# A change to a kernel

A Trainium2 kernel in raw Bass. Each change is traced through the code before it is run; then its result is given, and at the end why.

## The inputs

From the reference program:

~~~python
kernel_name = 'mk_gnn_ffn_d2_gnn_r8_d0b781'
~~~

The reference program's inputs, by name, type and shape:

~~~text
x: float32 [2500, 256]
src: int32 [80000]
dst: int32 [80000]
edge_type_8: int32 [80000]
L0_gnn_basis: float32 [4, 256, 256]
L0_gnn_comp: float32 [8, 4]
L0_gnn_loop_weight: float32 [256, 256]
L0_gnn_bias_param: float32 [256]
L0_ffn_attention_mask: float32 [8, 1, 1, 512]
L0_ffn_wr: float32 [256, 1]
L0_ffn_br: float32 [1]
L0_ffn_w1: float32 [256, 1024]
L0_ffn_b1: float32 [1024]
L0_ffn_w2: float32 [1024, 256]
L0_ffn_b2: float32 [256]
L1_gnn_g0: float32 [256]
L1_gnn_b0: float32 [256]
L1_gnn_W1a: float32 [256, 256]
L1_gnn_b1a: float32 [256]
L1_gnn_g1: float32 [256]
L1_gnn_bt1: float32 [256]
L1_gnn_W1b: float32 [256, 256]
L1_gnn_b1b: float32 [256]
L1_gnn_W2a: float32 [256, 256]
L1_gnn_b2a: float32 [256]
L1_gnn_g2: float32 [256]
L1_gnn_bt2: float32 [256]
L1_gnn_W2b: float32 [256, 256]
L1_gnn_b2b: float32 [256]
L1_ffn_sW1: float32 [256, 256]
L1_ffn_sb1: float32 [256]
L1_ffn_sW2: float32 [256, 128]
L1_ffn_sb2: float32 [128]
L1_ffn_sW3: float32 [128, 256]
L1_ffn_sb3: float32 [256]
L1_ffn_eW1: float32 [4, 256, 128]
L1_ffn_eb1: float32 [4, 128]
L1_ffn_eW2: float32 [4, 128, 64]
L1_ffn_eb2: float32 [4, 64]
L1_ffn_eW3: float32 [4, 64, 256]
L1_ffn_eb3: float32 [4, 256]
L1_ffn_gW: float32 [256, 4]
L1_ffn_gb: float32 [4]
~~~

## The kernel

This version passes the check below. Parts that the changes do not touch are left out, as marked.

~~~python
from contextlib import ExitStack
import concourse.bass as bass
from concourse import mybir
F32 = mybir.dt.float32
BF16 = mybir.dt.bfloat16
I32 = mybir.dt.int32
U16 = mybir.dt.uint16
ALU = mybir.AluOpType
ACT = mybir.ActivationFunctionType
AX = mybir.AxisListType.X
P = 128
N = 2500
D = 256
KD = D // P
E = 80000
TP = 125
NT = N // TP
TG = 4
G = NT // TG
GN = TP * TG
CH = E // P
CJ = CH // TP
U = 4
PRE = U
PAD = PRE + CH + 3 * U
R = 8
NB = 4
H = 1024
HM = H // P
KEEP = 1249
EPS = 1e-5
NE = 4
EH1, EH2 = 128, 64
FAR = 4096.0
EDGE_BANKS = (7, 0, 7)
SPREAD_BANKS = (((7, 0), (0, 0)), ((1, 0), (0, P)))
PARTS = 3
EXACT = 254.0
AB_ACT, AB_DVE = (0, 2, 4), (1, 3)
AB = 5
TB = 8
M3 = ((7, 5, 6), (2, 3, 4))
BLOCKS = [(0, 8), (8, 16), (16, 20)]
class Count:
    def __init__(self, sem):
        self.sem, self.base, self.k, self.reg, self.per = sem, 0, 0, None, 0
    def step(self, ins):
        ins.then_inc(self.sem, 1)
        self.k += 1
        return self.at(self.k)
    def at(self, k):
        return self.base + k if self.reg is None else self.reg * self.per + (self.base + k)
    def enter(self, reg, per):
        self.base, self.k, self.reg, self.per = self.base + self.k, 0, reg, per
    def leave(self, trips):
        assert self.k == self.per, (self.k, self.per)
        self.base, self.k, self.reg = self.base + trips * self.per, 0, None
def gnn_ffn_kernel(nc, a, out, h_table, x_table):
    with ExitStack() as ctx:
        def sb(name, shape, dt=F32):
            return ctx.enter_context(nc.sbuf_tensor(name, shape, dt))
        def sem(name):
            return ctx.enter_context(nc.semaphore(name))
        bank = [ctx.enter_context(nc.psum_tensor(f"bank{i}", [P, 512], F32)) for i in range(8)]
        bank16 = [b[:, :].bitcast(BF16) for b in bank]
        class Area:
            def __init__(self, name, words):
                self.t, self.words, self.n = sb(name, [P, words]), words, 0
            def take(self, words, parts=P, dt=None):
                v = self.t[0:parts, self.n:self.n + words]
                self.n += words
                assert self.n <= self.words, (self.n, self.words)
                return v if dt is None else v.bitcast(dt)
            def anew(self, at=0):
                self.n = at
                return self
        NH = N // 2
        X = sb("X", [TP, NT, D])
# ... lines 79 to 81 left out
        low = Area("low", 6500)
# ... lines 83 to 88 left out
        half = sb("half", [P, TG])
# ... lines 90 to 100 left out
        veps = sb("veps", [TP, TG])
        rstd = sb("rstd", [TP, NT])
# ... lines 103 to 136 left out
        nrm = low.anew(4100).take(TG * D, TP).rearrange("p (t d) -> p t d", t=TG)
# ... lines 138 to 142 left out
        onehot = mid.take(U * P).rearrange("p (u n) -> p u n", u=U)
        hot16 = mid.take(U * P // 2, P, BF16).rearrange("p (u n) -> p u n", u=U)
        hrow_of = mid.take(PAD, P, I32)
        agg = low.anew().take(NT * D, TP).rearrange("p (t d) -> p t d", t=NT)
        AT = adj.anew().take(NT * NH, TP, BF16).rearrange("p (t n) -> p t n", t=NT)
        at_flat = adj.anew().take(NT * NH, TP, BF16)
        XT = rows.anew().take(KD * N).rearrange("p (k n) -> p k n", k=KD)
        mid.anew()
        WB = mid.take(N)
        w1 = mid.take(KD * H).rearrange("p (k n) -> p k n", k=KD)
# ... lines 153 to 157 left out
        hT = low.take(HM * GN).rearrange("p (m n) -> p m n", m=HM)
        rank_tmp = [low.take(NH, TP, BF16) for _ in range(2)]
        diag = hT[0:TP, 0:5, :].rearrange("p a n -> p (a n)")
        Y = rows.anew().take(NT * D, TP).rearrange("p (t d) -> p t d", t=NT)
        Ys = mid.anew().take(PARTS * NT * D // 2, TP, BF16).rearrange("p (t s d) -> p t s d", s=PARTS, t=NT)
        ZT = mid.anew(mid.words - KD * N).take(KD * N).rearrange("p (g k n) -> p g k n", g=G, k=KD)
# ... lines 164 to 194 left out
        dve_order = sem("dve_order")
        dve_passed, sp_passed, pool_passed = sem("dve_passed"), sem("sp_passed"), sem("pool_passed")
        edges_f, edges_t, edges_ev = sem("edges_f"), sem("edges_t"), sem("edges_ev")
        spread_ok, spread_bc, lohi_ok, lohi_t, rng_ok = (sem(n) for n in (
            "spread_ok", "spread_bc", "lohi_ok", "lohi_t", "rng_ok"))
        ln_var, ln_rstd, ln_nrm, ln_t, ln_ev, ln_kept = (sem(n) for n in (
            "ln_var", "ln_rstd", "ln_nrm", "ln_t", "ln_ev", "ln_kept"))
        early_cols = sem("early_cols")
        w0_ok, h_mm, h_act, h_dve, hst_free, h_stored, table_ok = (sem(n) for n in (
            "w0_ok", "h_mm", "h_act", "h_dve", "hst_free", "h_stored", "table_ok"))
# ... lines 205 to 207 left out
        tile_sum, tile_read, a_act, a_dve, over_ok, at_t, at_ev, at_ok = (sem(n) for n in (
            "tile_sum", "tile_read", "a_act", "a_dve", "over_ok", "at_t", "at_ev", "at_ok"))
# ... lines 210 to 215 left out
        f1, f1e, f2, f2e = sem("f1"), sem("f1e"), sem("f2"), sem("f2e")
# ... lines 217 to 223 left out
        LN = {"stage0": 0, "stage1": 1, "stage2": 2, "stage3": 3}
        @block.sync
        def _(sp):
            def node_dma(dst, src, lo, hi, s):
                sp.dma_start(dst(0, lo), src(0, lo)).then_inc(s, 16)
                sp.dma_start(dst(lo, hi), src(lo, hi)).then_inc(s, 16)
# ... lines 230 to 241 left out
            with sp.Fori(0, NT // 2) as g:
                for u in range(2):
                    sp.wait_ge(h_act, g * 4 + (2 * u + 4))
                    sp.sem_inc(sp_passed, 1)
                    sp.wait_ge(h_dve, g * 6 + (3 * u + 6))
                    sp.sem_inc(sp_passed, 1)
                    for lo, hi in ((0, 112), (112, TP)):
# ... lines 249 to 253 left out
            sp.wait_ge(at_ok, 1)
            sp.dma_start(w1, a["L0_ffn_w1"].rearrange("(k p) n -> p k n", p=P)).then_inc(ld_ffn, 16)
            sp.dma_start(w2, a["L0_ffn_w2"].rearrange("(k p) n -> p k n", p=P)).then_inc(ld_ffn, 16)
            sp.dma_start(b2_row, a["L0_ffn_b2"].unsqueeze(0)).then_inc(ld_ffn, 16)
            sp.wait_ge(f2e, 4 + NT)
            for i, name in enumerate(("L1_gnn_W1a", "L1_gnn_W1b", "L1_gnn_W2a", "L1_gnn_W2b")):
                sp.dma_start(gw[:, i, :, :], a[name].rearrange("(k p) n -> p k n", p=P)).then_inc(ld_gin, 16)
            for dst, name in ((b1b_row, "L1_gnn_b1b"), (b2b_row, "L1_gnn_b2b")):
# ... lines 262 to 294 left out
        def _(pool):
# ... lines 296 to 298 left out
            pool.memset(m_exact[:, :], -EXACT).then_inc(consts, 1)
            pool.memset(half[:, :], -0.5).then_inc(consts, 1)
            pool.memset(tri[:, :], 1.0).then_inc(consts, 1)
            pool.memset(earlier[:, :], 1.0).then_inc(consts, 1)
# ... lines 303 to 319 left out
                               in_=earlier[:, :].rearrange("p (t e j) -> p t e j", t=TG, e=NE),
                               compare_op=ALU.is_gt, fill=0.0, base=0,
                               pattern=[[0, TG], [1, NE], [-1, NE]], channel_multiplier=0).then_inc(consts, 1)
            def col(dst, name, **kw):
                pool.dma_start(dst, a[name].rearrange("(m p) -> p m", **kw)).then_inc(ld_small, 16)
            col(b1_col[:, :], "L0_ffn_b1", p=P)
            for i, name in enumerate(("L1_gnn_g0", "L1_gnn_b0", "L1_gnn_b1a", "L1_gnn_g1", "L1_gnn_bt1",
# ... lines 327 to 331 left out
            pool.dma_start(eb2_col[:, :], a["L1_ffn_eb2"].rearrange("e p -> p e")).then_inc(ld_small, 16)
            pool.dma_start(wr_col[:, :], a["L0_ffn_wr"].rearrange("(k p) o -> p (k o)", p=P)).then_inc(ld_small, 16)
            pool.dma_start(br_col[:, :], a["L0_ffn_br"].partition_broadcast(P)).then_inc(ld_small, 16)
            def ln_root(g, ln):
                pool.wait_ge(ln_var, g + (ln * G + 1))
                pool.tensor_tensor(rstd[:, bass.ds(g * TG, TG)], veps[:, :], half[0:TP, 0:TG], ALU.pow).then_inc(ln_rstd, 1)
            with pool.Fori(0, G) as g:
                ln_root(g, 0)
            sent = pool.alloc_register("sent")
            pool.reg_mov(sent, 0)
            pool.wait_ge(rng_ok, 1)
# ... lines 343 to 351 left out
                        pool.indirect_dma_start(msg[:, u, :], None, h_table,
                                                bass.IndirectOffsetOnAxis(slot[:, u:u + 1], 0)).then_inc(gathered[u], 16)
                    pool.reg_add(sent, sent, U)
            with pool.Fori(0, G) as g:
                ln_root(g, 1)
                pool.wait_ge(ln_nrm, g * TG + (1 * NT + TG))
                xg = X[:, bass.ds(g * TG, TG), :]
                pool.tensor_tensor(xg, xg, nrm, ALU.add).then_inc(ln_kept, 1)
            with pool.Fori(0, G) as g:
                ln_root(g, 2)
            pool.wait_ge(flag_ok, 1)
            inexact = pool.value_load(flag[0:1, 0:1], min_val=0, max_val=1)
            pool.reg_mov(sent, 0)
            for times in range(3):
                pool.wait_ge(bn_ve_ok, 1 + times)
                pool.tensor_tensor(bn_rs[:, :], bn_ve[:, :], half[:, 0:KD], ALU.pow).then_inc(bn_rs_ok, 1)
                if times == 2:
                    break
# ... lines 370 to 389 left out
        def _(dve):
            order = Count(dve_order)
            def link(ins):
                dve.wait_ge(dve_order, order.step(ins))
            def mean_of(g, j):
                return means[:, bass.ds(g * TG + j, 1)]
            def layernorm(g, ln):
                for j in range(TG):
                    s = order.step(nc.vector.bn_stats(stats[:, j, :], X[:, bass.ds(g * TG + j, 1), :].rearrange("p a d -> p (a d)")))
                dve.wait_ge(dve_order, s)
                dve.sem_inc(dve_passed, 1)
                for j in range(TG):
                    s = order.step(nc.vector.bn_aggr(mv[:, j, :], stats[:, j, :]))
                dve.wait_ge(dve_order, s)
                nc.vector.tensor_scalar(veps[:, :], mv[:, :, 1], EPS, None, ALU.add).then_inc(ln_var, 1)
                link(nc.vector.tensor_copy(means[:, bass.ds(g * TG, TG)], mv[:, :, 0]))
                dve.wait_ge(ln_rstd, g + (ln * G + 1))
                dve.wait_ge(ln_t, g + (ln * G + 1))
                if ln == 1:
                    dve.wait_ge(ln_kept, g + 1)
                for j in range(TG):
                    nc.vector.tensor_scalar(nrm[:, j, :], X[:, bass.ds(g * TG + j, 1), :].rearrange("p a d -> p (a d)"),
                                            mean_of(g, j), rstd[:, bass.ds(g * TG + j, 1)], ALU.subtract, ALU.mult).then_inc(ln_nrm, 1)
            LN_STEPS = 2 * TG + 1
            dve.wait_ge(ld_x0, 32)
            layernorm(0, 0)
            dve.wait_ge(ld_w0, 64)
            for r2 in range(0, R, 2):
                for b in range(NB):
                    for r in (r2, r2 + 1):
# ... lines 420 to 423 left out
                        else:
                            dve.wait_ge(dve_order, order.at(order.k - 1))
                            order.step(nc.vector.scalar_tensor_tensor(out=w, in0=basis[:, b, :, :], scalar=c, in1=w,
                                                                      op0=ALU.mult, op1=ALU.add))
                dve.wait_ge(dve_order, order.at(order.k))
                dve.sem_inc(w0_ok, 1)
            def prepare_edges():
# ... lines 431 to 446 left out
            def edge_columns(i):
                dve.wait_ge(edges_t, max(i + 1, 2))
                dst = (src_of, hrow_of, dst_of)[i]
                v = dst[:, PRE:PRE + CH].rearrange("p (q j) -> p j q", j=CJ)
                nc.vector.tensor_copy(v[:, 0:4, :], bank[EDGE_BANKS[i]][:, 0:4 * TP].rearrange("p (j q) -> p j q", j=4)).then_inc(edges_ev, 1)
                nc.vector.tensor_copy(v[:, 4, :], bank[1][:, i * TP:(i + 1) * TP]).then_inc(edges_ev, 1)
# ... lines 453 to 465 left out
            def ranges():
                dve.wait_ge(lohi_t, 1)
                link(nc.vector.tensor_copy(lo_row, bank[0][0:1, 0:2 * NT]))
                firsts, ends, skips = (rng[:, i * NT:(i + 1) * NT] for i in range(3))
                link(nc.vector.tensor_tensor(skips, lo_row[:, 0:NT], lo_row[:, NT:2 * NT], ALU.subtract))
                link(nc.vector.tensor_scalar(skips, skips, U - 1, None, ALU.bitwise_and))
                order.step(nc.vector.tensor_scalar(ends, lo_row[:, NT:2 * NT], float(PRE), None, ALU.add))
                link(nc.vector.tensor_scalar(firsts, lo_row[:, 0:NT], float(PRE), None, ALU.add))
                nc.vector.tensor_tensor(firsts, firsts, skips, ALU.subtract).then_inc(rng_ok, 1)
            def stage0(g, more, after=()):
                for j in range(TG):
                    dve.wait_ge(hst_free, g * TG + (j + 1))
                    for b in (2, 3):
                        dve.wait_ge(h_mm, g * (5 * TG) + (5 * j + b + 1))
                        nc.vector.tensor_copy(hst[:, j % 2, b * 512:(b + 1) * 512], bank[2 + b][0:TP, :]).then_inc(h_dve, 1)
                    dve.wait_ge(h_mm, g * (5 * TG) + (5 * j + 5))
                    xt = X[:, bass.ds(g * TG + j, 1), :].rearrange("p a d -> p (a d)")
                    nc.vector.tensor_tensor(xt, xt, bank[6][0:TP, 0:D], ALU.add).then_inc(h_dve, 1)
                    if j == 0 and more:
                        layernorm(g + 1, 0)
# ... lines 486 to 496 left out
            made = dve.alloc_register("made")
            dve.reg_mov(made, 0)
            dve.wait_ge(rng_ok, 1)
            def hots(t, col, offset, rows_of=None):
                n = dve.snap(made, min_val=0, max_val=NT * PAD)
                for u in range(U):
                    c = col + (u + offset) % U
                    if u == U - 1 and rows_of is not None:
                        read_rows(rows_of)
                    dve.wait_ge(used, n + (u + 1))
                    nc.vector.tensor_copy(slot[:, u:u + 1], hrow_of[:, bass.ds(c, 1)]).then_inc(slot_ok, 1)
                    targets = node_no[:, bass.ds(t * TP, P)]
                    nc.vector.tensor_scalar(hot16[:, u, :], targets, dst_of[:, bass.ds(c, 1)], None, ALU.is_equal).then_inc(hot, 1)
                    nc.vector.tensor_scalar(hot_src[:, u, :], node_no[:, 0:N], src_of[:, bass.ds(c, 1)], None, ALU.is_equal).then_inc(hot, 1)
                    nc.vector.tensor_scalar(onehot[:, u, :], targets, dst_of[:, bass.ds(c, 1)], None, ALU.is_equal).then_inc(hot, 1)
                dve.reg_add(made, made, U)
            def read_rows(t):
                dve.wait_ge(tile_sum, t + 1)
                dve.wait_ge(at_t, t * len(BLOCKS) + 1)
                dve.wait_ge(over_ok, t + 1)
                for i in AB_DVE:
                    nc.vector.tensor_copy(abf[:, i * GN:(i + 1) * GN], bank[1 + i][0:TP, 0:GN]).then_inc(a_dve, 1)
            def hot_tile(t, before):
                first = dve.value_load(rng[0:1, bass.ds(t, 1)], min_val=1, max_val=PRE + CH - 1)
                end = dve.value_load(rng[0:1, bass.ds(t + NT, 1)], min_val=PRE + 1, max_val=PRE + CH + 2 * U)
                hots(t, first, U - 1, t - 1 if before else None)
                with dve.Fori(first + U, end, U) as c:
                    hots(t, c, 0)
            hot_tile(0, False)
            with dve.Fori(1, NT) as t:
                hot_tile(t, True)
            read_rows(NT - 1)
            dve.wait_ge(h_dve, 3 + 3 * NT)
            dve.wait_ge(tile_read, 1 + NT)
            link(nc.vector.tensor_tensor(X[:, :, :], X[:, :, :], agg, ALU.add))
            dve.wait_ge(at_ev, 2 + len(BLOCKS) * NT)
            step = N + TP
            own = at_flat[:, 0:(NT - 1) * step].rearrange("p (t q) -> p t q", q=step)[:, :, 0:TP]
            last = at_flat[:, (NT - 1) * step:NT * N]
            nc.vector.tensor_tensor(own, own, ident16[0:TP, 0:TP].unsqueeze(1).to_broadcast([TP, NT - 1, TP]), ALU.add).then_inc(at_ok, 1)
            nc.vector.tensor_tensor(last, last, ident16[0:TP, 0:TP], ALU.add).then_inc(at_ok, 1)
            dve.wait_ge(over_ok, 1 + NT)
            nc.vector.tensor_reduce(over_max[:, :], over[:, :], AX, ALU.max).then_inc(over_max_ok, 1)
# ... lines 540 to 544 left out
            dve.wait_ge(ld_small, 16 * 15)
            for k in range(KD):
                nc.vector.tensor_scalar(wr_rep[:, k, :], ones[:, :], wr_col[:, k:k + 1], None, ALU.mult).then_inc(wr_ok, 1)
            with dve.Fori(0, G) as g:
                order.enter(g, LN_STEPS)
                layernorm(g, 1)
            order.leave(G)
            dve.wait_ge(wb_ok, 1 + G)
            dve.wait_ge(ln_kept, 1 + G)
            wb_t = WB[0:TP, :].rearrange("p (t q) -> p t q", t=NT)
            diag_t = diag.rearrange("p (t q) -> p t q", t=NT)
            link(nc.vector.tensor_tensor(diag_t, wb_t, ident[0:TP, 0:TP].unsqueeze(1).to_broadcast([TP, NT, TP]), ALU.mult))
# ... lines 557 to 559 left out
            for t in range(NT):
                at, w = t * TP, wcol[:, t:t + 1]
                if t:
                    dve.wait_ge(dve_order, order.at(order.k - 2))
                    order.step(nc.vector.tensor_scalar(rank_tmp[0][:, 0:at], WB[0:TP, 0:at], w, None, ALU.is_ge, ALU.add,
                                                       accum_out=cnt[:, 0, t:t + 1]))
                    dve.wait_ge(dve_order, order.at(order.k - 2))
                order.step(nc.vector.tensor_scalar(rank_tmp[1][:, at:N], WB[0:TP, at:N], w, None, ALU.is_gt, ALU.add,
                                                   accum_out=cnt[:, 1, t:t + 1]))
                if t:
                    dve.wait_ge(dve_order, order.at(order.k - 2))
                s = order.step(nc.vector.scalar_tensor_tensor(out=rank_tri, in0=WB[0:TP, at:at + TP], scalar=w,
                                                              in1=tri[:, :], op0=ALU.is_equal, op1=ALU.mult,
                                                              accum_out=cnt[:, 2, t:t + 1]))
            dve.wait_ge(dve_order, s)
            link(nc.vector.tensor_tensor(rank[:, :], cnt[:, 0, :], cnt[:, 1, :], ALU.add))
            link(nc.vector.tensor_tensor(rank[:, :], rank[:, :], cnt[:, 2, :], ALU.add))
            link(nc.vector.scalar_tensor_tensor(out=gate_w[:, :], in0=rank[:, :], scalar=float(KEEP), in1=wcol[:, :],
                                                op0=ALU.is_lt, op1=ALU.mult))
            def first_ffn(g):
                for j in range(TG):
                    dve.wait_ge(f2, g * TG + (2 * (j // 2) + 2))
                    xt = X[:, bass.ds(g * TG + j, 1), :].rearrange("p a d -> p (a d)")
                    s = order.step(nc.vector.scalar_tensor_tensor(
                        out=xt, in0=bank[4 + j // 2][0:TP, j % 2 * D:(j % 2 + 1) * D],
                        scalar=gate_w[:, bass.ds(g * TG + j, 1)], in1=xt, op0=ALU.mult, op1=ALU.add))
                dve.wait_ge(dve_order, s)
                dve.sem_inc(f2e, TG)
                layernorm(g, 2)
            def bn_group(g):
                dve.wait_ge(ln_t, g + (2 * G + 2))
                for k in range(KD):
                    nc.vector.bn_stats(bn_st[:, k, bass.ds(g, 1), :].rearrange("p a s -> p (a s)"),
                                       bank[k][:, 0:GN]).then_inc(ln_ev, 1)
            first_ffn(0)
            with dve.Fori(1, G) as g:
                order.enter(g - 1, TG + LN_STEPS)
                bn_group(g - 1)
                first_ffn(g)
            order.leave(G - 1)
            bn_group(G - 1)
            def bn_affine(i_gamma, i_beta, times):
                for k in range(KD):
                    s = order.step(nc.vector.bn_aggr(bn_mv[:, k, :], bn_st[:, k, :, :].rearrange("p g s -> p (g s)")))
                dve.wait_ge(dve_order, s)
                nc.vector.tensor_scalar(bn_ve[:, :], bn_mv[:, :, 1], EPS, None, ALU.add).then_inc(bn_ve_ok, 1)
                dve.wait_ge(bn_rs_ok, times)
                link(nc.vector.tensor_tensor(bn_sc[:, :], bn_rs[:, :], gin_col[:, i_gamma, :], ALU.mult))
                link(nc.vector.tensor_tensor(bn_ms[:, :], bn_mv[:, :, 0], bn_sc[:, :], ALU.mult))
                link(nc.vector.tensor_tensor(bn_bi[:, :], gin_col[:, i_beta, :], bn_ms[:, :], ALU.subtract))
            dve.wait_ge(ln_ev, 2 * 2 * G + 2 * G)
            bn_affine(0, 1, 1)
            dve.wait_ge(ld_gin, 96)
# ... lines 613 to 617 left out
            def split(g, layer):
                n = 2 * G * layer
                ts = bass.ds(g * TG, TG)
                dve.wait_ge(split_a, g * 2 + (n + 1))
                nc.vector.tensor_tensor(res, Y[:, ts, :], Ys[:, ts, 0, :], ALU.subtract).then_inc(split_d, 1)
                dve.wait_ge(split_d, g * 2 + (n + 1))
                dve.wait_ge(split_a, g * 2 + (n + 2))
                nc.vector.tensor_tensor(Ys[:, ts, 2, :], res, Ys[:, ts, 1, :], ALU.subtract).then_inc(split_d, 1)
# ... lines 626 to 686 left out
            def v3(i):
                return small[:, i, :].rearrange("p (t e) -> p t e", t=TG)
            def over_e(col):
                return col.unsqueeze(2).to_broadcast([TP, TG, NE])
# ... lines 691 to 737 left out
        def _(act):
            def ln_copy(g, ln, dst):
                act.wait_ge(ln_t, g + (ln * G + 2))
                for k in range(KD):
                    nc.scalar.activation(dst(k), bank[k][:, 0:GN], ACT.Copy).then_inc(ln_ev, 1)
            EARLY = (TG - 1) * TP
            def keep_early(g):
                act.wait_ge(ln_t, g + 2)
                for k in range(KD):
                    nc.scalar.activation(pT0[:, k, 0:EARLY], bank[k][:, 0:EARLY], ACT.Copy).then_inc(early_cols, 1)
            def keep_late(g):
                for k in range(KD):
                    nc.scalar.activation(pT0[:, k, EARLY:GN], bank[k][:, EARLY:GN], ACT.Copy).then_inc(ln_ev, 1)
            keep_early(0)
            keep_late(0)
            def stage0(g, more):
                for j in range(TG):
                    if j == TG - 1 and more:
                        keep_early(g + 1)
                    act.wait_ge(hst_free, g * TG + (j + 1))
                    for b in (0, 1):
                        act.wait_ge(h_mm, g * (5 * TG) + (5 * j + b + 1))
                        nc.scalar.activation(hst[:, j % 2, b * 512:(b + 1) * 512], bank[2 + b][0:TP, :], ACT.Copy).then_inc(h_act, 1)
                if more:
                    act.wait_ge(h_mm, g * (5 * TG) + 5 * TG)
                    keep_late(g + 1)
# ... lines 764 to 767 left out
            with act.Fori(0, NT) as t:
                act.wait_ge(tile_sum, t + 1)
                act.wait_ge(at_t, t * len(BLOCKS) + 1)
                act.wait_ge(over_ok, t + 1)
                for i in AB_ACT:
                    nc.scalar.activation(abf[:, i * GN:(i + 1) * GN], bank[1 + i][0:TP, 0:GN], ACT.Copy).then_inc(a_act, 1)
                    if i == 0:
                        nc.scalar.activation(agg[:, bass.ds(t, 1), :].rearrange("p a d -> p (a d)"), bank[0][0:TP, 0:D], ACT.Copy).then_inc(tile_read, 1)
                for b, (lo, hi) in enumerate(BLOCKS):
                    act.wait_ge(at_t, t * len(BLOCKS) + (b + 2))
                    nc.scalar.activation(AT[:, lo:hi, bass.ds(t * TP, TP)],
                                         bank16[6 + b % 2][0:TP, :].rearrange("p (s n) -> p s n", n=P)[:, 0:hi - lo, 0:TP],
                                         ACT.Copy).then_inc(at_ev, 1)
                act.wait_ge(a_act, t * 3 + 6)
                act.wait_ge(a_dve, t * 2 + 4)
# ... lines 783 to 789 left out
            with act.Fori(0, G) as g:
                act.wait_ge(diag_ok, 1)
                for m in range(HM):
                    act.wait_ge(f1, g * HM + (m + 1))
                    nc.scalar.activation(hT[:, m, :], bank[m % 4][:, 0:GN], ACT.Gelu_apprx_tanh,
                                         bias=b1_col[:, m:m + 1]).then_inc(f1e, 1)
            act.wait_ge(flag_ok, 1)
            inexact = act.value_load(flag[0:1, 0:1], min_val=0, max_val=1)
            def round_rows(g, layer):
                n = 2 * G * layer
                ts = bass.ds(g * TG, TG)
                if layer == 0:
                    act.wait_ge(y_ok, g * TG + TG)
                else:
                    act.wait_ge(c2e, g * TG + (TG + 2))
                nc.scalar.activation(Ys[:, ts, 0, :], Y[:, ts, :], ACT.Copy).then_inc(split_a, 1)
                act.wait_ge(split_d, g * 2 + (n + 1))
                nc.scalar.activation(Ys[:, ts, 1, :], res, ACT.Copy).then_inc(split_a, 1)
            with act.Fori(0, G) as g:
                round_rows(g, 0)
# ... lines 810 to 831 left out
                def activate(g):
                    for h in range(2):
                        act.wait_ge(c2, g * TG + (layer * NT + 2 * h + 2))
                        for k in range(KD):
                            half_z = ZT[:, bass.ds(g, 1), k, h * GN // 2:(h + 1) * GN // 2].rearrange("p a n -> p (a n)")
                            nc.scalar.activation(zs[:, h, k, :], half_z, ACT.Relu,
                                                 bias=bn_bi[:, k:k + 1], scale=bn_sc[:, k:k + 1]).then_inc(zs_ok, 1)
# ... lines 839 to 871 left out
        def _(pe):
# ... lines 873 to 880 left out
            pe.sem_inc(hst_free, 2)
            pe.sem_inc(tile_read, 1)
            pe.sem_inc(f1e, 4)
            pe.sem_inc(f2e, 4)
            pe.sem_inc(c1e, KD)
            pe.sem_inc(c2e, 2)
            pe.sem_inc(a_act, 3)
# ... lines 888 to 892 left out
            pe.sem_inc(m1e, 2)
            pe.sem_inc(o_ok, 2)
            pe.sem_inc(ln_t, 1)
            pe.sem_inc(ln_kept, 1)
            pe.sem_inc(wb_ok, 1)
            def ln_transposes(g, ln, ev_before):
                pe.wait_ge(ln_nrm, g * TG + (ln * NT + TG))
                if ev_before is not None:
                    pe.wait_ge(ln_ev, ev_before)
                for k in range(KD):
                    for j in range(TG):
                        last = nc.tensor.transpose(bank[k][:, j * TP:(j + 1) * TP], nrm[:, j, k * P:(k + 1) * P], ident[0:TP, 0:TP])
                last.then_inc(ln_t, 1)
            def edge_columns(i):
                pe.wait_ge(edges_f, 1)
                pe.wait_ge(ln_ev, 2 * KD)
                if i == 2:
                    pe.wait_ge(edges_ev, 4)
                for j in range(CJ):
                    dst = bank[EDGE_BANKS[i]][:, j * TP:(j + 1) * TP] if j < CJ - 1 else bank[1][:, i * TP:(i + 1) * TP]
                    last = nc.tensor.transpose(dst, edge_f[:, i, j * P:(j + 1) * P], ident[0:TP, 0:TP])
                last.then_inc(edges_t, 1)
            def spread_limits():
                pe.wait_ge(edges_ev, 6)
                pe.wait_ge(ln_ev, G * KD)
                pe.wait_ge(spread_ok, 2)
                for i in range(2):
                    for (b, at), lo, hi in zip(SPREAD_BANKS[i], (0, 512), (512, CH)):
                        last = mm(bank[b][0:NT, at:at + hi - lo], ones[0:TP, 0:NT], spread[:, i, lo:hi], start=True, stop=True)
                last.then_inc(spread_bc, 1)
            def limits_to_row():
                pe.wait_ge(lohi_ok, 1)
                for i in range(2):
                    last = mm(bank[0][0:1, i * NT:(i + 1) * NT], lohi[:, i:i + 1], ident[0:NT, 0:NT], start=True, stop=True)
                last.then_inc(lohi_t, 1)
# ... lines 928 to 979 left out
            def counters():
                return (pe.snap(summed, min_val=1, max_val=4 * NT * PAD),
                        pe.snap(landed, min_val=16, max_val=4 * 16 * NT * PAD))
            def count_round():
                pe.reg_add(summed, summed, U)
                pe.reg_add(landed, landed, 16)
            def transpose_rows(t, banks):
                pe.wait_ge(a_act, t * 3 + 6)
                pe.wait_ge(a_dve, t * 2 + 4)
                for b in banks:
                    lo, hi = BLOCKS[b]
                    pe.wait_ge(at_ev, t * len(BLOCKS) + (b + 1))
                    for s in range(lo, hi):
                        last = nc.tensor.transpose(bank16[6 + b % 2][0:TP, (s - lo) * P:(s - lo) * P + TP],
                                                   abf[:, s * TP:(s + 1) * TP], ident16[0:TP, 0:TP])
                    last.then_inc(at_t, 1)
# ... lines 996 to 1011 left out
                def whole_round():
                    n, l = counters()
                    for u in range(U):
                        chunk(t, u, n, l)
                    count_round()
# ... lines 1017 to 1029 left out
            pe.wait_ge(at_ev, 2 + len(BLOCKS) * NT)
            mm(bank[7][0:1, 0:1], over_max[:, :], ones[0:TP, 0:1], start=True, stop=True).then_inc(over_mm, 1)
            pe.wait_ge(flag_ok, 1)
            inexact = pe.value_load(flag[0:1, 0:1], min_val=0, max_val=1)
# ... lines 1034 to 1036 left out
            with pe.Fori(0, G) as g:
                ln_transposes(g, 1, g * KD + KD * G)
                pe.wait_ge(ln_ev, g * KD + (KD * G + KD))
                pe.wait_ge(wb_ok, g + 1)
                for k in range(KD):
                    last = mm(bank[2][:, 0:GN], wr_rep[:, k, :], XT[:, k, bass.ds(g * GN, GN)], start=(k == 0), stop=(k == KD - 1))
                last.then_inc(wb_mm, 1)
            pe.wait_ge(wb_ok, 1 + G)
            pe.wait_ge(ld_ffn, 48)
            pe.wait_ge(ld_small, 16 * 15)
            def first_ffn(g, before):
                if before:
                    pe.wait_ge(ln_ev, g * KD + (2 * KD * G - KD))
                for m in range(HM):
                    pe.wait_ge(f1e, g * HM + (m + 1))
                    for k in range(KD):
                        last = mm(bank[m % 4][:, 0:GN], w1[:, k, m * P:(m + 1) * P], XT[:, k, bass.ds(g * GN, GN)],
                                  start=(k == 0), stop=(k == KD - 1))
                    last.then_inc(f1, 1)
                pe.wait_ge(f1e, g * HM + (HM + 4))
                if before:
                    ln_transposes(g - 1, 2, None)
                for j in range(TG):
                    pe.wait_ge(f2e, g * TG + (2 * (j // 2) + 2))
                    o = bank[4 + j // 2][0:TP, j % 2 * D:(j % 2 + 1) * D]
                    for m in range(HM):
                        mm(o, hT[:, m, j * TP:(j + 1) * TP], w2[:, m, :], start=(m == 0), stop=False)
                    mm(o, ones[0:1, 0:TP], b2_row, start=False, stop=True).then_inc(f2, 1)
            first_ffn(0, False)
            with pe.Fori(1, G) as g:
                first_ffn(g, True)
            ln_transposes(G - 1, 2, 3 * KD * G - KD)
            pe.wait_ge(bn_ok, 4)
            for q in range(4):
# ... lines 1071 to 1073 left out
            for layer in range(2):
                def few_round(new):
                    n = pe.snap(summed, min_val=1, max_val=4 * NT * PAD)
                    l = pe.snap(landed, min_val=16, max_val=4 * 16 * NT * PAD)
                    for u in range(U):
                        pe.wait_ge(few_made, n + u)
                        pe.wait_ge(few_landed[u], l)
                        mm(bank[0][:, 0:D], few_hot[:, u, :], few_msg[:, u, :], start=new and u == 0, stop=True,
                           skip_group_check=True).then_inc(few_used, 1)
                    pe.reg_add(summed, summed, U)
                    pe.reg_add(landed, landed, 16)
                with pe.If(inexact > 0):
                    pe.wait_ge(ln_ev, 3 * KD * G)
                    with pe.Fori(0, NT) as t:
                        first = pe.value_load(rng[0:1, bass.ds(t, 1)], min_val=1, max_val=PRE + CH - 1)
# ... lines 1089 to 1189 left out
GATE_STEPS = 15
_INS = ["x", "src", "dst", "edge_type_8", "L0_gnn_basis", "L0_gnn_comp", "L0_gnn_loop_weight", "L0_gnn_bias_param",
# ... lines 1192 to 1196 left out
def kernel(**inputs):
# ... lines 1198 to 1203 left out
    for name in _INS:
        v = _np.ascontiguousarray(inputs[name])
        arrays[f"in_{name}"] = v
        args[name] = nc.dram_tensor(f"in_{name}", v.shape, _mybir.dt.from_np(v.dtype), kind="ExternalInput").ap()
    out = nc.dram_tensor("out_dram", (N, D), _mybir.dt.float32, kind="ExternalOutput").ap()
    h_table = nc.dram_tensor("h_table", (N * R, D), _mybir.dt.float32, kind="Internal").ap()
    x_table = nc.dram_tensor("x_table", (N, D), _mybir.dt.float32, kind="Internal").ap()
# ... lines 1211 to 1214 left out
~~~

## The check

Each version is built for the chip and then run in the instruction-level simulator with its race detector on. The run must end, and the outputs must be finite and agree with the reference within bounds. A version can fail by a data race, a semaphore race, a deadlock, NaN or inf, wrong values, a read of memory that it has not written, or a refusal by the build. The simulator fills memory that was never written with NaN and refuses most reads of bytes that still belong to an earlier tile. The race detector takes semaphore waits and drains, with what follows from them, as order. Queue order serves between TensorE's matmuls and transposes, except in the row-tile case below; on another engine it does not order a compute instruction's write after an earlier compute instruction's read, whatever the distance. It also counts as data races, when nothing orders them, two engines on one PSUM bank and 32-partition quadrant, reads included; two matmuls from different row tiles of one tiling mode into one bank and quadrant; and two Pool instructions in which different Q7 cores both read or both write the same 16 partitions, the cores being counted from each operand's start partition. A wait on an engine's compute instruction covers its earlier compute instructions. Most reads of SBUF or PSUM bytes last written under another tensor's name are refused, padding included.

## Change 1, to the kernel above

~~~diff
--- before.py
+++ after.py
@@ -143,7 +143,6 @@
         onehot = mid.take(U * P).rearrange("p (u n) -> p u n", u=U)
         hot16 = mid.take(U * P // 2, P, BF16).rearrange("p (u n) -> p u n", u=U)
         hrow_of = mid.take(PAD, P, I32)
-        agg = low.anew().take(NT * D, TP).rearrange("p (t d) -> p t d", t=NT)
         AT = adj.anew().take(NT * NH, TP, BF16).rearrange("p (t n) -> p t n", t=NT)
         at_flat = adj.anew().take(NT * NH, TP, BF16)
         XT = rows.anew().take(KD * N).rearrange("p (k n) -> p k n", k=KD)
@@ -197,8 +196,8 @@
         edges_f, edges_t, edges_ev = sem("edges_f"), sem("edges_t"), sem("edges_ev")
         spread_ok, spread_bc, lohi_ok, lohi_t, rng_ok = (sem(n) for n in (
             "spread_ok", "spread_bc", "lohi_ok", "lohi_t", "rng_ok"))
-        ln_var, ln_rstd, ln_nrm, ln_t, ln_ev, ln_kept = (sem(n) for n in (
-            "ln_var", "ln_rstd", "ln_nrm", "ln_t", "ln_ev", "ln_kept"))
+        ln_var, ln_rstd, ln_nrm, ln_t, ln_ev = (sem(n) for n in (
+            "ln_var", "ln_rstd", "ln_nrm", "ln_t", "ln_ev"))
         early_cols = sem("early_cols")
         w0_ok, h_mm, h_act, h_dve, hst_free, h_stored, table_ok = (sem(n) for n in (
             "w0_ok", "h_mm", "h_act", "h_dve", "hst_free", "h_stored", "table_ok"))
@@ -255,7 +254,7 @@
             sp.dma_start(w1, a["L0_ffn_w1"].rearrange("(k p) n -> p k n", p=P)).then_inc(ld_ffn, 16)
             sp.dma_start(w2, a["L0_ffn_w2"].rearrange("(k p) n -> p k n", p=P)).then_inc(ld_ffn, 16)
             sp.dma_start(b2_row, a["L0_ffn_b2"].unsqueeze(0)).then_inc(ld_ffn, 16)
-            sp.wait_ge(f2e, 4 + NT)
+            sp.wait_ge(f2e, 8 + NT)
             for i, name in enumerate(("L1_gnn_W1a", "L1_gnn_W1b", "L1_gnn_W2a", "L1_gnn_W2b")):
                 sp.dma_start(gw[:, i, :, :], a[name].rearrange("(k p) n -> p k n", p=P)).then_inc(ld_gin, 16)
             for dst, name in ((b1b_row, "L1_gnn_b1b"), (b2b_row, "L1_gnn_b2b")):
@@ -320,6 +319,11 @@
                                in_=earlier[:, :].rearrange("p (t e j) -> p t e j", t=TG, e=NE),
                                compare_op=ALU.is_gt, fill=0.0, base=0,
                                pattern=[[0, TG], [1, NE], [-1, NE]], channel_multiplier=0).then_inc(consts, 1)
+            def ln_root(g, ln):
+                pool.wait_ge(ln_var, g + (ln * G + 1))
+                pool.tensor_tensor(rstd[:, bass.ds(g * TG, TG)], veps[:, :], half[0:TP, 0:TG], ALU.pow).then_inc(ln_rstd, 1)
+            with pool.Fori(0, G) as g:
+                ln_root(g, 0)
             def col(dst, name, **kw):
                 pool.dma_start(dst, a[name].rearrange("(m p) -> p m", **kw)).then_inc(ld_small, 16)
             col(b1_col[:, :], "L0_ffn_b1", p=P)
@@ -332,11 +336,6 @@
             pool.dma_start(eb2_col[:, :], a["L1_ffn_eb2"].rearrange("e p -> p e")).then_inc(ld_small, 16)
             pool.dma_start(wr_col[:, :], a["L0_ffn_wr"].rearrange("(k p) o -> p (k o)", p=P)).then_inc(ld_small, 16)
             pool.dma_start(br_col[:, :], a["L0_ffn_br"].partition_broadcast(P)).then_inc(ld_small, 16)
-            def ln_root(g, ln):
-                pool.wait_ge(ln_var, g + (ln * G + 1))
-                pool.tensor_tensor(rstd[:, bass.ds(g * TG, TG)], veps[:, :], half[0:TP, 0:TG], ALU.pow).then_inc(ln_rstd, 1)
-            with pool.Fori(0, G) as g:
-                ln_root(g, 0)
             sent = pool.alloc_register("sent")
             pool.reg_mov(sent, 0)
             pool.wait_ge(rng_ok, 1)
@@ -352,13 +351,9 @@
                         pool.indirect_dma_start(msg[:, u, :], None, h_table,
                                                 bass.IndirectOffsetOnAxis(slot[:, u:u + 1], 0)).then_inc(gathered[u], 16)
                     pool.reg_add(sent, sent, U)
-            with pool.Fori(0, G) as g:
-                ln_root(g, 1)
-                pool.wait_ge(ln_nrm, g * TG + (1 * NT + TG))
-                xg = X[:, bass.ds(g * TG, TG), :]
-                pool.tensor_tensor(xg, xg, nrm, ALU.add).then_inc(ln_kept, 1)
-            with pool.Fori(0, G) as g:
-                ln_root(g, 2)
+            for ln in (1, 2):
+                with pool.Fori(0, G) as g:
+                    ln_root(g, ln)
             pool.wait_ge(flag_ok, 1)
             inexact = pool.value_load(flag[0:1, 0:1], min_val=0, max_val=1)
             pool.reg_mov(sent, 0)
@@ -393,7 +388,7 @@
                 dve.wait_ge(dve_order, order.step(ins))
             def mean_of(g, j):
                 return means[:, bass.ds(g * TG + j, 1)]
-            def layernorm(g, ln):
+            def ln_stats(g, ln):
                 for j in range(TG):
                     s = order.step(nc.vector.bn_stats(stats[:, j, :], X[:, bass.ds(g * TG + j, 1), :].rearrange("p a d -> p (a d)")))
                 dve.wait_ge(dve_order, s)
@@ -401,15 +396,19 @@
                 for j in range(TG):
                     s = order.step(nc.vector.bn_aggr(mv[:, j, :], stats[:, j, :]))
                 dve.wait_ge(dve_order, s)
+                if ln == 1:
+                    dve.wait_ge(ln_rstd, g + ln * G)
                 nc.vector.tensor_scalar(veps[:, :], mv[:, :, 1], EPS, None, ALU.add).then_inc(ln_var, 1)
                 link(nc.vector.tensor_copy(means[:, bass.ds(g * TG, TG)], mv[:, :, 0]))
+            def ln_apply(g, ln):
                 dve.wait_ge(ln_rstd, g + (ln * G + 1))
                 dve.wait_ge(ln_t, g + (ln * G + 1))
-                if ln == 1:
-                    dve.wait_ge(ln_kept, g + 1)
                 for j in range(TG):
                     nc.vector.tensor_scalar(nrm[:, j, :], X[:, bass.ds(g * TG + j, 1), :].rearrange("p a d -> p (a d)"),
                                             mean_of(g, j), rstd[:, bass.ds(g * TG + j, 1)], ALU.subtract, ALU.mult).then_inc(ln_nrm, 1)
+            def layernorm(g, ln):
+                ln_stats(g, ln)
+                ln_apply(g, ln)
             LN_STEPS = 2 * TG + 1
             dve.wait_ge(ld_x0, 32)
             layernorm(0, 0)
@@ -497,6 +496,7 @@
             made = dve.alloc_register("made")
             dve.reg_mov(made, 0)
             dve.wait_ge(rng_ok, 1)
+            dve.wait_ge(h_dve, 3 + 3 * NT)
             def hots(t, col, offset, rows_of=None):
                 n = dve.snap(made, min_val=0, max_val=NT * PAD)
                 for u in range(U):
@@ -515,6 +515,9 @@
                 dve.wait_ge(at_t, t * len(BLOCKS) + 1)
                 dve.wait_ge(over_ok, t + 1)
                 for i in AB_DVE:
+                    if i == AB_DVE[1]:
+                        xt = X[:, bass.ds(t, 1), :].rearrange("p a d -> p (a d)")
+                        nc.vector.tensor_tensor(xt, xt, bank[0][0:TP, 0:D], ALU.add).then_inc(tile_read, 1)
                     nc.vector.tensor_copy(abf[:, i * GN:(i + 1) * GN], bank[1 + i][0:TP, 0:GN]).then_inc(a_dve, 1)
             def hot_tile(t, before):
                 first = dve.value_load(rng[0:1, bass.ds(t, 1)], min_val=1, max_val=PRE + CH - 1)
@@ -526,9 +529,7 @@
             with dve.Fori(1, NT) as t:
                 hot_tile(t, True)
             read_rows(NT - 1)
-            dve.wait_ge(h_dve, 3 + 3 * NT)
             dve.wait_ge(tile_read, 1 + NT)
-            link(nc.vector.tensor_tensor(X[:, :, :], X[:, :, :], agg, ALU.add))
             dve.wait_ge(at_ev, 2 + len(BLOCKS) * NT)
             step = N + TP
             own = at_flat[:, 0:(NT - 1) * step].rearrange("p (t q) -> p t q", q=step)[:, :, 0:TP]
@@ -545,12 +546,22 @@
             dve.wait_ge(ld_small, 16 * 15)
             for k in range(KD):
                 nc.vector.tensor_scalar(wr_rep[:, k, :], ones[:, :], wr_col[:, k:k + 1], None, ALU.mult).then_inc(wr_ok, 1)
-            with dve.Fori(0, G) as g:
-                order.enter(g, LN_STEPS)
-                layernorm(g, 1)
-            order.leave(G)
+            def normalise_rows(g):
+                ln_apply(g, 1)
+                dve.wait_ge(ln_nrm, g * TG + (NT + TG))
+                xg = X[:, bass.ds(g * TG, TG), :]
+                return order.step(nc.vector.tensor_tensor(xg, xg, nrm, ALU.add))
+            ln_stats(0, 1)
+            with dve.Fori(0, G - 1) as g:
+                order.enter(g, LN_STEPS + 1)
+                ln_stats(g + 1, 1)
+                normalise_rows(g)
+            order.leave(G - 1)
+            dve.wait_ge(dve_order, order.at(order.k))
+            x_complete = normalise_rows(G - 1)
             dve.wait_ge(wb_ok, 1 + G)
-            dve.wait_ge(ln_kept, 1 + G)
+            dve.wait_ge(dve_order, x_complete)
+            dve.wait_ge(ln_t, 1 + 2 * G)
             wb_t = WB[0:TP, :].rearrange("p (t q) -> p t q", t=NT)
             diag_t = diag.rearrange("p (t q) -> p t q", t=NT)
             link(nc.vector.tensor_tensor(diag_t, wb_t, ident[0:TP, 0:TP].unsqueeze(1).to_broadcast([TP, NT, TP]), ALU.mult))
@@ -576,12 +587,12 @@
             link(nc.vector.tensor_tensor(rank[:, :], rank[:, :], cnt[:, 2, :], ALU.add))
             link(nc.vector.scalar_tensor_tensor(out=gate_w[:, :], in0=rank[:, :], scalar=float(KEEP), in1=wcol[:, :],
                                                 op0=ALU.is_lt, op1=ALU.mult))
-            def first_ffn(g):
+            def first_ffn(g, odd):
                 for j in range(TG):
                     dve.wait_ge(f2, g * TG + (2 * (j // 2) + 2))
                     xt = X[:, bass.ds(g * TG + j, 1), :].rearrange("p a d -> p (a d)")
                     s = order.step(nc.vector.scalar_tensor_tensor(
-                        out=xt, in0=bank[4 + j // 2][0:TP, j % 2 * D:(j % 2 + 1) * D],
+                        out=xt, in0=bank[4 + 2 * odd + j // 2][0:TP, j % 2 * D:(j % 2 + 1) * D],
                         scalar=gate_w[:, bass.ds(g * TG + j, 1)], in1=xt, op0=ALU.mult, op1=ALU.add))
                 dve.wait_ge(dve_order, s)
                 dve.sem_inc(f2e, TG)
@@ -591,12 +602,13 @@
                 for k in range(KD):
                     nc.vector.bn_stats(bn_st[:, k, bass.ds(g, 1), :].rearrange("p a s -> p (a s)"),
                                        bank[k][:, 0:GN]).then_inc(ln_ev, 1)
-            first_ffn(0)
-            with dve.Fori(1, G) as g:
-                order.enter(g - 1, TG + LN_STEPS)
-                bn_group(g - 1)
-                first_ffn(g)
-            order.leave(G - 1)
+            first_ffn(0, 0)
+            with dve.Fori(0, (G - 1) // 2) as pair_no:
+                order.enter(pair_no, 2 * (TG + LN_STEPS))
+                for odd, g in ((1, pair_no * 2 + 1), (0, pair_no * 2 + 2)):
+                    bn_group(g - 1)
+                    first_ffn(g, odd)
+            order.leave((G - 1) // 2)
             bn_group(G - 1)
             def bn_affine(i_gamma, i_beta, times):
                 for k in range(KD):
@@ -771,8 +783,6 @@
                 act.wait_ge(over_ok, t + 1)
                 for i in AB_ACT:
                     nc.scalar.activation(abf[:, i * GN:(i + 1) * GN], bank[1 + i][0:TP, 0:GN], ACT.Copy).then_inc(a_act, 1)
-                    if i == 0:
-                        nc.scalar.activation(agg[:, bass.ds(t, 1), :].rearrange("p a d -> p (a d)"), bank[0][0:TP, 0:D], ACT.Copy).then_inc(tile_read, 1)
                 for b, (lo, hi) in enumerate(BLOCKS):
                     act.wait_ge(at_t, t * len(BLOCKS) + (b + 2))
                     nc.scalar.activation(AT[:, lo:hi, bass.ds(t * TP, TP)],
@@ -791,7 +801,7 @@
                 act.wait_ge(diag_ok, 1)
                 for m in range(HM):
                     act.wait_ge(f1, g * HM + (m + 1))
-                    nc.scalar.activation(hT[:, m, :], bank[m % 4][:, 0:GN], ACT.Gelu_apprx_tanh,
+                    nc.scalar.activation(hT[:, m, :], bank[(m + 2) % 4][:, 0:GN], ACT.Gelu_apprx_tanh,
                                          bias=b1_col[:, m:m + 1]).then_inc(f1e, 1)
             act.wait_ge(flag_ok, 1)
             inexact = act.value_load(flag[0:1, 0:1], min_val=0, max_val=1)
@@ -881,7 +891,7 @@
             pe.sem_inc(hst_free, 2)
             pe.sem_inc(tile_read, 1)
             pe.sem_inc(f1e, 4)
-            pe.sem_inc(f2e, 4)
+            pe.sem_inc(f2e, 8)
             pe.sem_inc(c1e, KD)
             pe.sem_inc(c2e, 2)
             pe.sem_inc(a_act, 3)
@@ -893,7 +903,6 @@
             pe.sem_inc(m1e, 2)
             pe.sem_inc(o_ok, 2)
             pe.sem_inc(ln_t, 1)
-            pe.sem_inc(ln_kept, 1)
             pe.sem_inc(wb_ok, 1)
             def ln_transposes(g, ln, ev_before):
                 pe.wait_ge(ln_nrm, g * TG + (ln * NT + TG))
@@ -1044,27 +1053,28 @@
             pe.wait_ge(wb_ok, 1 + G)
             pe.wait_ge(ld_ffn, 48)
             pe.wait_ge(ld_small, 16 * 15)
-            def first_ffn(g, before):
-                if before:
-                    pe.wait_ge(ln_ev, g * KD + (2 * KD * G - KD))
+            def first_ffn(g, odd, before):
                 for m in range(HM):
+                    if m == 2 and before:
+                        pe.wait_ge(ln_ev, g * KD + (2 * KD * G - KD))
                     pe.wait_ge(f1e, g * HM + (m + 1))
                     for k in range(KD):
-                        last = mm(bank[m % 4][:, 0:GN], w1[:, k, m * P:(m + 1) * P], XT[:, k, bass.ds(g * GN, GN)],
+                        last = mm(bank[(m + 2) % 4][:, 0:GN], w1[:, k, m * P:(m + 1) * P], XT[:, k, bass.ds(g * GN, GN)],
                                   start=(k == 0), stop=(k == KD - 1))
                     last.then_inc(f1, 1)
                 pe.wait_ge(f1e, g * HM + (HM + 4))
-                if before:
-                    ln_transposes(g - 1, 2, None)
                 for j in range(TG):
                     pe.wait_ge(f2e, g * TG + (2 * (j // 2) + 2))
-                    o = bank[4 + j // 2][0:TP, j % 2 * D:(j % 2 + 1) * D]
+                    o = bank[4 + 2 * odd + j // 2][0:TP, j % 2 * D:(j % 2 + 1) * D]
                     for m in range(HM):
                         mm(o, hT[:, m, j * TP:(j + 1) * TP], w2[:, m, :], start=(m == 0), stop=False)
                     mm(o, ones[0:1, 0:TP], b2_row, start=False, stop=True).then_inc(f2, 1)
-            first_ffn(0, False)
-            with pe.Fori(1, G) as g:
-                first_ffn(g, True)
+                if before:
+                    ln_transposes(g - 1, 2, None)
+            first_ffn(0, 0, False)
+            with pe.Fori(0, (G - 1) // 2) as pair_no:
+                first_ffn(pair_no * 2 + 1, 1, True)
+                first_ffn(pair_no * 2 + 2, 0, True)
             ln_transposes(G - 1, 2, 3 * KD * G - KD)
             pe.wait_ge(bn_ok, 4)
             for q in range(4):
~~~

### Trace

1. Hunks in order.
- The `agg` view is removed from Area `low`.
- Semaphore `ln_kept` is removed.
- SP waits `f2e` at `8 + NT`.
- Pool's `ln_root` loop for ln 0 moves ahead of the small-column DMAs; the ln 1 loop loses its X add.
- DVE `layernorm` splits into `ln_stats`/`ln_apply`, with a new `ln_rstd` wait for ln 1.
- The `h_dve` wait moves ahead of the hot loops.
- `read_rows` adds bank 0 into X and increments `tile_read`; the ACT copy into `agg` is removed, and so is the whole-X add.
- The ln 1 loop becomes software-pipelined, with the X add on DVE.
- The first FFN alternates banks 4,5 and 6,7. Its f1 banks rotate to `(m + 2) % 4`, the initial `f2e` is 8, `ln_transposes(g - 1, 2)` moves after the second matmuls, and loops run in pairs.

2. Area `low`. The removed line also reset `low.n`. Would `hT` now start elsewhere? `nrm` ends at 4100 + 1024 = 5124. `hT` takes 8*500 = 4000, and two `rank_tmp` take 1250 each: 6500 in all, exactly `low.words`. Under the old line `low.n` was 5120 before these takes, which would have failed the assertion at 9120. So a reset must stand in the left-out lines between `agg` and `hT`, and `hT` still starts at 0. `nrm` at 4100..5124 overlaps `rank_tmp`, not `hT`.

3. Pool's move. The ln 0 loop waits `ln_var` 1..5, which DVE gives during stage 0. Do those steps need `ld_small`? The printed waits on `ld_small` are DVE's `16 * 15` after the hot loops and PE's before the first FFN; both come after stage 0. The count of 15 DMAs is unchanged. `half` is written by a memset before the selects, as previously; DMAs that formerly stood between carried no completion wait for it in the printed text. The lines that order the memset (303 to 319) are left out, but they lie before both positions.

4. `tile_read` and bank 0. PE preloads 1; DVE adds one per tile, ending at 21 = `1 + NT`. The add reads `bank[0][0:TP, 0:D]` after `tile_sum >= t + 1`, `at_t` and `over_ok`, the same waits ACT had. One PSUM input and one SBUF input, fp32 out to SBUF: legal for VectorE.
Does PE deadlock waiting for `tile_read`? The body of `tile` is partly left out. For tile t, DVE reaches `read_rows(t - 1)` at u = 3, after `used` waits n+1, n+2, n+3, and before n+4. All n chunks of earlier tiles are consumed by PE without anything of tile t, so a preload of U = 4 (the depth of the hot buffers, its line left out) passes these. `read_rows(t - 1)` then waits for nothing of tile t. PE's tile t already depended on that same `read_rows` through `a_dve` in `transpose_rows`. No cycle appears.

5. Other users of bank 0 that relied on ACT having read it. PE's `wait_ge(at_ev, 2 + len(BLOCKS) * NT)` formerly covered the ACT copy. Now ACT's last `at_ev` needs the transposes, which need `a_dve >= 19*2 + 4 = 42`, the copy for i = 3 of the last tile. The X add is issued immediately before that copy (`if i == AB_DVE[1]`), and a wait on an engine's compute instruction covers its earlier compute instructions. The chain still covers bank 0.

6. X in `read_rows`. Stage 0 writes X on DVE with `h_dve`; 3 per tile, preload 3, gives 63 = `3 + 3 * NT`. The wait now precedes the hot loops. Can it hang? The increments are DVE's own stage 0 instructions; the calls fall in left-out lines before `made`. Each tile adds its own X slice once. `tile_read >= 21` then orders all adds before `ln_stats(0, 1)` reads X.

7. ln 1 pipeline. `ln_stats(0,1)` waits `ln_rstd >= 5`: the five ln 0 roots. Iteration 0: `ln_stats(1,1)` waits 6, meaning Pool has read `veps` of group 0; Pool needs only `ln_var` 6, already given. Then `ln_apply(0,1)` waits `ln_rstd` 6 and `ln_t` 6 = preload 1 + 5. Middle, g = 2: stats of group 3 wait `ln_rstd` 8; apply waits 8 and `ln_t` 8, the transposes of group 1. Last, g = 4 outside: 10 and 10. `means` and `rstd` are indexed by group, so computing group g + 1 early leaves group g's values.
`mv` and `stats` are closed by `link` and the `dve_order` waits.

8. The DVE add `xg += nrm`. RAW on `nrm` and WAR on X: `wait_ge(ln_nrm, g * TG + (NT + TG))`, 24 for g = 0, 40 for g = 4, equal to 20 + 4(g+1). The next `ln_apply` overwrites `nrm`, which the add reads; queue order would not suffice. In iteration g the wait on `bn_stats` of group g + 1 covers the preceding add. Before the last group, `order.at(order.k)` after `leave` is the base, i.e. the add of group 3. Steps per trip: 4 + 4 + 1 + 1 = 10 = `LN_STEPS + 1`, so `leave` asserts correctly.

9. After ln 1. `rank_tmp` overlays `nrm`, which PE transposes read: `ln_t >= 11` = 1 + 10 covers them, and `x_complete` covers DVE's own add. Pool no longer touches `nrm`. For ln 2, `rstd` is rewritten after `ln_var` 11 and up, from a DVE instruction later than all ln 1 reads. `veps` for ln 2 group 0 follows `ln_rstd >= 10`.

10. f2 banks. Group g must wait for group g - 2. PE waits `f2e` at 4g + 2 and 4g + 4; values run 8, 12, 16... For g = 1: 8 met by the preload, banks 6,7 fresh. g = 2: 12, meaning DVE finished group 0 in banks 4,5. g = 4: 20, meaning groups 0..2 finished. DVE uses the same `4 + 2 * odd + j // 2`, with odd = 1 for groups 1, 3. SP's 28 = 8 + 20 means all groups. Bank 6,7 predecessors: the ACT reads are closed by `at_ev`, and the over-max value by `flag_ok`.

11. f1 banks. The rotation has period 4 and HM = 8, so the preload of 4 in `f1e` still frees the same bank. m = 0,1 use banks 2,3; wb's bank 2 is closed by `wb_ok >= 1 + G`. m = 2,3 use 0,1, hence the moved `ln_ev` wait: g = 1: 20; g = 2: 22, `bn_group(0)`; g = 4: 26, `bn_group(2)`. ln 0 and ln 1 give 20, so these match. For g = 0, banks 0,1 are closed by `ln_ev` 20 in the wb loop.
ACT uses `(m + 2) % 4` too.

12. `ln_transposes(g - 1, 2)` after f2: banks 0,1 held m = 6,7; `f1e >= 8g + 12` closes all gelu reads. Is there a cycle? DVE `bn_group(0)` waits `ln_t` 12, PE's transposes at the end of group 1, which need `f2e` 8 and `ln_nrm` 44, both available after `first_ffn(0, 0)`. DVE group 1 then finds f2 at 8. PE group 2 needs `ln_ev` 22, already given by `bn_group(0)`. Group 3 needs 24 and `f2e` 16, from `bn_group(1)` and DVE group 1. The final transposes wait 28, `bn_group(3)`. `nrm` is rewritten only after `ln_t >= g + 11`. No cycle.

13. hT. ACT's gelu for group g + 1 waits f1, a matmul issued after group g's f2 matmuls. The Trainium skill's TensorE page says matmuls complete in program order, so hT is free by then.

14. Pair loops: (G - 1)//2 = 2 trips give groups 1..4. Order steps are 2*(4 + 9) = 26, as entered. `pair_no * 2 + 1` times TG is the kind of expression already used for `g + 1`.

15. Weighing. No fault follows from the printed lines. The riskiest new access is DVE's read of bank 0 in `read_rows`, closed for later PE writers by `tile_read` and by `a_dve` through its position before the last copy. The remaining doubt lies in left-out parts of `tile` and any unseen use of `ln_kept`, `agg` or `f2e`. The forecast is that the version passes.

Verdict before the run: it passes the check (chance of passing: 88 in 100).

### Result

The version passed the check.

## Why change 1 passed

A near version failed with a data race:

~~~text
RaceCondition: Single-core race (core 0)
WRITE(low) without proper synchronization with prior op READ(low) which is DVE instruction #3035, but this WRITE is only synchronized with DVE instructions through #3034.
Prior Instruction I-1646 : DVE TensorTensor wait:S[ln_nrm]>=R[DVE_tmp_1643] out=[dt.float32@X_set:R[DVE_tmp_1590][[5120, 125], [1, 1024]]] in=[dt.float32@X_set:R[DVE_tmp_1590][[5120, 125], [1, 1024]], dt.float32@low_set+4100:[[6500, 125], [1, 1024]]] op=AluOpType.add  update:S[dve_order]++1
[cut]
~~~

From that version to this one:

~~~diff
--- before.py
+++ after.py
@@ -558,4 +558,5 @@
                 normalise_rows(g)
             order.leave(G - 1)
+            dve.wait_ge(dve_order, order.at(order.k))
             x_complete = normalise_rows(G - 1)
             dve.wait_ge(wb_ok, 1 + G)
~~~

The easiest place to break is the new X add, which moves from Pool to DVE. It reads `nrm`, and the next `ln_apply` overwrites `nrm`. The deciding rule, from the check's text, is that queue order on DVE does not order a write after an earlier read.

Inside the loop, `ln_stats(g + 1, 1)` comes between two `normalise_rows` calls. Its `dve.wait_ge(dve_order, s)` on later `bn_stats` steps covers the previous add. The last `normalise_rows(G - 1)` has no statistics in front of it. There, `dve.wait_ge(dve_order, order.at(order.k))` waits for the base after `leave`, which is the order step of group 3's add.

The near version lacks only this line. Its message names the prior read as a DVE add with `in` at `low_set+4100` and update `dve_order`. That is the X add reading `nrm`. The unnamed WRITE to `low` is likely the last group's first normalising `tensor_scalar`. It is synchronised "only" through #3034, one instruction short of the add. That is consistent with `ln_t`: PE's transposes wait on `ln_nrm`, which does not include the add.

On a chip. No chip run of this version is shown, and a pass in the simulator leaves that open.

The trace in hindsight. Step 8 decided it: it names the add's read of `nrm`, says queue order would not suffice, and closes the last group with `order.at(order.k)` as the base after `leave`, exactly the line the near version lacks. Step 15 ranks bank 0 riskier, but the closure in step 8 stands. Step 3 has one slip without effect: `ln_var` 1 comes from `layernorm(0, 0)`, which stands before stage 0, and stage 0 gives only 2..5. Recounted: 10 order steps per trip, `ln_t` 11, `f2e` 28 and `ln_ev` 28 all agree.

Steps 2, 3, 4 and 6 rested partly on left-out lines: the reset of `low`, the ordering of `half`, the preload of `used`, and the call sites and preload of `h_dve`. The pass settles the doubts of step 15 about `tile` and unseen uses of `ln_kept`, `agg` or `f2e`, for the check only.

To carry over. When a pipelined loop's last trip is peeled and a DVE instruction there rewrites a buffer that an earlier DVE instruction read, check that the peeled trip has its own wait covering that read, since the loop's cover may come from work that the peeled trip omits.
